# A change to a kernel

A Trainium2 kernel in raw Bass. Each change is traced through the code before it is run; then its result is given, and at the end why.

## The inputs

From the reference program:

~~~python
kernel_name = 'mk_xattn_ffn_d1_seqx_r8_f7d4ae'
~~~

The reference program's inputs, by name, type and shape:

~~~text
x: float32 [64, 128, 128]
ctx_1024: float32 [64, 120, 128]
fside_1x1xSxS2_0: float32 [1, 1, 128, 120]
L0_xattn_Wq: float32 [1024, 128]
L0_xattn_Wk: float32 [1024, 128]
L0_xattn_Wv: float32 [1024, 128]
L0_xattn_Wp: float32 [128, 1024]
L0_ffn_gate_w: float32 [8, 128]
L0_ffn_w_gate: float32 [8, 512, 128]
L0_ffn_w_up: float32 [8, 512, 128]
L0_ffn_w_down: float32 [8, 128, 512]
~~~

## The kernel

This version passes the check below. Parts that the changes do not touch are left out, as marked.

~~~python
from contextlib import ExitStack
import concourse.bass as bass
from concourse import mybir
ALU = mybir.AluOpType
ACT = mybir.ActivationFunctionType
AX = mybir.AxisListType.X
F32 = mybir.dt.float32
F16 = mybir.dt.float16
U32 = mybir.dt.uint32
EPS = 1e-5
WSCALE = 16.0
FRONT = 5
DRAIN = 3
def cross_attention_moe_kernel(nc, x, ctx_t, bias, wqkv_t, wp_t, gate_t, ffn_w, out):
    S, B, D = x.shape
    K = ctx_t.shape[2]
    HD = wqkv_t.shape[1] // 3
    PAIRS = wp_t.shape[1]
    H = 2 * PAIRS
    DH = HD // H
    GROUPS = 4
    GH = H // GROUPS
    GP = PAIRS // GROUPS
    E = gate_t.shape[1]
    I = ffn_w.shape[1] // (3 * E)
    CAP = S // E * 2
    WCH = ffn_w.shape[1] // B
    SCORE = float(D) ** -0.5 / (WSCALE * WSCALE)
    assert S == 128 and D == 128 and DH == 64 and B % 16 == 0 and CAP == 32
    QK = GP * (S + K)
    OW = DH + 1
    with ExitStack() as ctx:
# ... lines 33 to 41 left out
        logits = sb("logits", [S, B, E], F32)
# ... lines 43 to 50 left out
def attention(nc, v):
    x, ctx_t, bias, wqkv_t, wp_t, gate_t, ffn_w = (v[n] for n in (
        "x", "ctx_t", "bias", "wqkv_t", "wp_t", "gate_t", "ffn_w"))
    S, B, D, K, HD, H, DH, E = (v[n] for n in ("S", "B", "D", "K", "HD", "H", "DH", "E"))
    PAIRS, GROUPS, GH, GP, WCH, SCORE, QK, OW = (v[n] for n in (
        "PAIRS", "GROUPS", "GH", "GP", "WCH", "SCORE", "QK", "OW"))
    x_sb, xg_hi, xg_lo, ffn_hi, ffn_lo, logits, ident, iota, gate_sb = (v[n] for n in (
        "x_sb", "xg_hi", "xg_lo", "ffn_hi", "ffn_lo", "logits", "ident", "iota", "gate_sb"))
    with ExitStack() as ctx:
# ... lines 60 to 68 left out
        wp_sb = sb("wp_sb", [2 * DH, PAIRS, D], F32)
        bias_sb = sb("bias_sb", [S, K], F32)
        half = sb("half", [128, 2], F32)
        ctx_f = two("ctx_f", [D, K], F32)
        ctx_hi = two("ctx_hi", [D, K], F16)
        ctx_lo = two("ctx_lo", [D, K], F16)
# ... lines 75 to 82 left out
        xT_hi = two("xT_hi", [D, S], F16)
        xT_lo = two("xT_lo", [D, S], F16)
        x2T = sb("x2T", [D, S], F32)
        qk_hi = two("qk_hi", [128, GROUPS, QK], F16)
        qk_lo = two("qk_lo", [128, GROUPS, QK], F16)
        v_hi = two("v_hi", [128, H, OW], F16)
        v_lo = two("v_lo", [128, H, DH], F16)
        neg = two("neg", [S, GH, K], F32)
        negmax = two("negmax", [S, GH], F32)
        probs = two("probs", [S, GH, K], F32)
        pT_hi = two("pT_hi", [128, GH, S], F16)
        pT_lo = two("pT_lo", [128, GH, S], F16)
        rsum = sb("rsum", [S, GH], F32)
        o_sb = two("o_sb", [S, GH, DH], F32)
        oT = two("oT", [2 * DH, GP, S], F32)
        w_f = sb("w_f", [D, 3 * HD], F32)
        bk_s = [bank("bk_s0"), bank("bk_s1")]
        bk_t, bk_a, bk_b, bk_o, bk_x, bk_y = (bank(n) for n in (
            "bk_t", "bk_a", "bk_b", "bk_o", "bk_x", "bk_y"))
# ... lines 102 to 110 left out
        xT_written, x2T_written = sem("xT_written"), sem("x2T_written")
        xT_hi_ready, xT_lo_ready, x2T_ready = sem("xT_hi_ready"), sem("xT_lo_ready"), sem("x2T_ready")
        qk_written, qk_hi_ready, qk_lo_ready = sem("qk_written"), sem("qk_hi_ready"), sem("qk_lo_ready")
        v_written, v_hi_ready, v_lo_ready = sem("v_written"), sem("v_hi_ready"), sem("v_lo_ready")
        scores_written, neg_ready, probs_ready = sem("scores_written"), sem("neg_ready"), sem("probs_ready")
        pT_written, pT_hi_ready, pT_lo_ready = sem("pT_written"), sem("pT_hi_ready"), sem("pT_lo_ready")
        pv_written, o_ready = sem("pv_written"), sem("o_ready")
        oT_written, oT_ready = sem("oT_written"), sem("oT_ready")
        proj_written, x1_ready = sem("proj_written"), sem("x1_ready")
        logits_written, logits_ready = sem("logits_written"), sem("logits_ready")
        first, last = -1, B + DRAIN
        loop_end = B - 1
        assert (loop_end - FRONT) % 2 == 0
        def live(b):
            return not isinstance(b, int) or 0 <= b < B
        def upto(count):
            return min(count, B) if isinstance(count, int) else count
        def some(count):
            return not isinstance(count, int) or count > 0
        def alone(eng):
            eng.nop(nofuse=True)
        def slots(eng, slot, end=last, loop_end=loop_end, first=first):
# ... lines 133 to 139 left out
        def behind(t, g, k):
            return t - 1 + (g - k) // GROUPS, (g - k) % GROUPS
        block = ctx.enter_context(nc.Block())
        @block.sync
        def _(sp):
            def slot(t, par):
# ... lines 146 to 150 left out
                sp.dma_start(ctx_f[par][:, :], ctx_t[:, t, :]).then_inc(loaded, 16)
# ... lines 152 to 154 left out
                sp.dma_start(wst[par][:, :], src).then_inc(loaded, 16)
            slots(sp, slot, end=B, first=0)
        @block.gpsimd
        def _(pool):
# ... lines 159 to 162 left out
            for i in range(2):
                pool.memset(v_hi[i][:, :, DH:OW], 1.0).then_inc(const_ready, 1)
# ... lines 165 to 170 left out
            def split(src, hi, lo, done):
                pool.tensor_copy(hi, src).then_inc(pool_chain, 1)
                return lambda: pool.tensor_tensor(lo, src, hi, ALU.subtract).then_inc(done, 1)
            def slot(t, par):
# ... lines 175 to 184 left out
                if live(t + 1):
                    pool.wait_ge(loaded, (t + 2) * 48)
                    if some(4 * t):
                        pool.wait_ge(v_written, 4 * t)
                    i = (par + 1) % 2
# ... lines 190 to 192 left out
                    pool.tensor_tensor(ctx_lo[i][:, :], ctx_f[i][:, :], ctx_hi[i][:, :],
                                       ALU.subtract).then_inc(ctx_ready, 1)
                if live(t):
# ... lines 196 to 198 left out
                    pool.tensor_scalar(wsc[:, :], wst[par][:, :], WSCALE, None, ALU.mult).then_inc(pool_chain, 1)
                    pool.wait_ge(pool_chain, c[2])
                    at = bass.ds(t * WCH, WCH) if not isinstance(t, int) else slice(t * WCH, (t + 1) * WCH)
                    alone(pool)
                    pool.tensor_copy(ffn_hi[:, at], wsc[:, :]).then_inc(pool_chain, 1)
                    pool.wait_ge(pool_chain, c[3])
                    pool.tensor_tensor(ffn_lo[:, at], wsc[:, :], ffn_hi[:, at], ALU.subtract).then_inc(ffnw_ready, 1)
                if live(t - 3):
                    pool.wait_ge(xn2_ready, t - 2)
                    alone(pool)
                    pool.tensor_copy(xg_hi[:, t - 3, :], xn2[:, :]).then_inc(pool_chain, 1)
                    pool.wait_ge(pool_chain, c[4])
                    pool.tensor_tensor(xg_lo[:, t - 3, :], xn2[:, :], xg_hi[:, t - 3, :],
                                       ALU.subtract).then_inc(xg_ready, 1)
            def chain(t):
                def before(t, lag, each):
                    return each * (t - lag) if not isinstance(t, int) else each * min(max(t - lag, 0), B)
                c = 1 + before(t, -1, 1) if not isinstance(t, int) else 1 + (t + 1)
                c = c + before(t, -1, 1) + before(t, 0, 2) + before(t, 3, 1)
                out = [c + 1]
                for part, k in ((t + 1, 1), (t, 2), (t - 3, 1)):
                    for _ in range(k):
                        out.append(out[-1] + (1 if live(part) else 0))
                return out
            slots(pool, slot)
        @block.scalar
        def _(act):
            act.dma_start(w_f[:, :], wqkv_t).then_inc(loaded_w, 16)
            act.dma_start(bias_sb[:, :], bias).then_inc(loaded_b, 16)
            act.dma_start(wp_sb[:, :, :], wp_t).then_inc(loaded_b, 16)
            act.dma_start(gate_sb[:, :], gate_t).then_inc(loaded_b, 16)
            act.wait_ge(loaded_w, 16)
# ... lines 231 to 236 stand in the diff
                    if some(4 * b1 + g1 - 1):
# ... lines 238 to 243 stand in the diff
                        act.wait_ge(pT_written, n - 1)
                    for i in range(GH):
# ... lines 246 to 288 stand in the diff
            nc.vector.tensor_scalar(bias_sb[:, :], bias_sb[:, :], 1.0 / SCORE, None,
                                    ALU.mult).then_inc(bias_ready, 1)
            dve.wait_ge(w_hi_ready, 1)
            nc.vector.scalar_tensor_tensor(out=w_lo[:, :], in0=w_f[:, :], scalar=WSCALE, in1=w_hi[:, :],
                                           op0=ALU.mult, op1=ALU.subtract).then_inc(w_ready, 1)
            dve.wait_ge(bias_ready, 1)
            dve.wait_ge(const_ready, 7)
            def chain(t):
                if not isinstance(t, int):
                    return (t + 1) + (t - 3) + 4 * (t - 1) - 2
                part = lambda lag: min(max(t - lag, 0), B)
# ... lines 300 to 305 stand in the diff
                        dve.wait_ge(probs_ready, n - 1)
                    alone(dve)
                    for i in range(GH):
                        r = nc.vector.tensor_tensor_reduce(
                            out=neg[g % 2][:, i, :], in0=bk_s[i % 2][:, (i // 2) * K:(i // 2 + 1) * K],
                            in1=bias_sb[:, :], scale=-SCORE, scalar=3.0e38, op0=ALU.add, op1=ALU.min,
                            accum_out=negmax[g % 2][:, i:i + 1])
                    r.then_inc(neg_ready, 1)
                if g == 0 and live(t - 3):
                    dve.wait_ge(proj_written, 4 * (t - 3) + 4)
                    nc.vector.tensor_tensor(x_sb[:, t - 3, :], x_sb[:, t - 3, :], bk_y[:, 0:D],
                                            ALU.add).then_inc(x1_ready, 1)
                    dve.wait_ge(x1_ready, t - 2)
                    alone(dve)
                    nc.vector.bn_stats(stats[:, 1, :], x_sb[:, t - 3, :]).then_inc(dve_chain, 1)
                    c = c + 1
                if g == 0 and live(t + 1):
                    dve.wait_ge(loaded, (t + 2) * 48)
                    alone(dve)
                    nc.vector.bn_stats(stats[:, 0, :], x_sb[:, t + 1, :]).then_inc(dve_chain, 1)
                    c = c + 1
                if g == 0:
                    if some(c):
                        dve.wait_ge(dve_chain, c)
                    if some(t + 1):
                        dve.wait_ge(rstd_ready, t + 1)
                    parts = [k for k, b in ((0, t + 1), (1, t - 3)) if live(b)]
                    alone(dve)
# ... lines 334 to 339 stand in the diff
                    if some(4 * b1 + g1 - 1):
                        dve.wait_ge(pv_written, 4 * b1 + g1 - 1)
                    nc.vector.tensor_tensor(pT_lo[g1 % 2][0:K, :, :].rearrange("p a b -> p (a b)"), bk_t[0:K, :],
                                            pT_hi[g1 % 2][0:K, :, :].rearrange("p a b -> p (a b)"),
                                            ALU.subtract).then_inc(pT_lo_ready, 1)
                b2, g2 = behind(t, g, 2)
                if live(b2):
                    dve.wait_ge(pv_written, 4 * b2 + g2 + 1)
                    o = bk_o[:, 0:GH * OW].rearrange("p (a b) -> p a b", a=GH)
                    nc.vector.reciprocal(rsum[:, :], o[:, :, DH]).then_inc(dve_chain, 1)
                    c = c + 1
                    if some(c):
                        dve.wait_ge(dve_chain, c)
                    if some(4 * b2 + g2 - 1):
                        dve.wait_ge(oT_written, 4 * b2 + g2 - 1)
                    nc.vector.scalar_tensor_tensor(
# ... lines 356 to 374 stand in the diff
                        dve.wait_ge(xT_written, t + 1)
                        nc.vector.tensor_scalar(xn[:, :], x_sb[:, t + 1, :], mv[:, 0, 0:1], rstd[:, 0:1],
                                                ALU.subtract, ALU.mult).then_inc(xn_ready, 1)
                    if live(t - 3):
                        if some(t - 3):
                            dve.wait_ge(x2T_written, t - 3)
                        if some(t - 3):
# ... lines 382 to 394 stand in the diff
                for g in range(GROUPS):
                    c = step(t, par, g, c)
            slots(dve, slot)
        @block.tensor
        def _(pe):
            pe.wait_ge(const_ready, 7)
            pe.wait_ge(loaded_b, 48)
            def product(out, lhs, rhs, **kw):
                (lh, ll), (rh, rl) = lhs, rhs
                nc.tensor.matmul(out, lh, rh, start=True, stop=False)
                nc.tensor.matmul(out, ll, rh, start=False, stop=False)
                return nc.tensor.matmul(out, lh, rl, start=False, stop=True)
            def step(t, par, g):
                n = 4 * (t - 1) + g
                if live(t - 1):
                    p1 = (par + 1) % 2
                    pe.wait_ge(qk_lo_ready, n + 1)
                    if some(n):
                        pe.wait_ge(neg_ready, n)
                    for j in range(GP):
                        for lo_q, lo_k in ((0, 0), (1, 0), (0, 1)):
                            for h in range(2):
                                r = slice(DH * h, DH * (h + 1))
                                q = (qk_hi, qk_lo)[lo_q][p1][r, g, j * S:(j + 1) * S]
                                k = (qk_hi, qk_lo)[lo_k][p1][r, g, GP * S + j * K:GP * S + (j + 1) * K]
                                m = nc.tensor.matmul(bk_s[h][:, j * K:(j + 1) * K], q, k,
                                                     start=lo_q + lo_k == 0, stop=lo_k == 1)
                    m.then_inc(scores_written, 1)
                b1, g1 = behind(t, g, 1)
                if live(b1):
# ... lines 425 to 427 left out
                    for i in range(GH):
                        m = nc.tensor.transpose(bk_t[0:K, i * S:(i + 1) * S], probs[g1 % 2][:, i, :], ident[:, :])
                    m.then_inc(pT_written, 1)
                b2, g2 = behind(t, g, 2)
                if live(b2):
                    p2 = (par + 1) % 2 if g >= 2 else par
                    pe.wait_ge(pT_lo_ready, 4 * b2 + g2 + 1)
                    pe.wait_ge(v_lo_ready, 4 * b2 + g2 + 1)
                    if some(4 * b2 + g2):
                        pe.wait_ge(o_ready, 4 * b2 + g2)
                    for i in range(GH):
                        h = GH * g2 + i
                        ph, pl = pT_hi[g2 % 2][0:K, i, :], pT_lo[g2 % 2][0:K, i, :]
                        nc.tensor.matmul(bk_o[:, i * OW:(i + 1) * OW], ph, v_hi[p2][0:K, h, :], start=True, stop=False)
                        nc.tensor.matmul(bk_o[:, i * OW:i * OW + DH], ph, v_lo[p2][0:K, h, :], start=False, stop=False)
                        m = nc.tensor.matmul(bk_o[:, i * OW:(i + 1) * OW], pl, v_hi[p2][0:K, h, :], start=False, stop=True)
                    m.then_inc(pv_written, 1)
                if live(t):
                    if g == 0:
                        if some(1):
                            pe.wait_ge(w_ready, 1)
                        pe.wait_ge(xT_lo_ready, t + 1)
                        pe.wait_ge(ctx_ready, t + 1)
                    if some(4 * t + g):
                        pe.wait_ge(qk_lo_ready, 4 * t + g)
                    xT = xT_hi[par][:, :], xT_lo[par][:, :]
                    cT = ctx_hi[par][:, :], ctx_lo[par][:, :]
                    for j in range(GP):
                        for base, at, wide, r in ((0, j * S, S, xT), (HD, GP * S + j * K, K, cT)):
                            c = base + 2 * DH * (GP * g + j)
                            w = w_hi[:, c:c + 2 * DH], w_lo[:, c:c + 2 * DH]
                            m = product(bk_a[:, at:at + wide], w, r)
                    m.then_inc(qk_written, 1)
                if g == 0:
                    if some(upto(t - 3)):
                        pe.wait_ge(logits_ready, upto(t - 3))
                if live(t):
                    if some(4 * t + g):
                        pe.wait_ge(v_lo_ready, 4 * t + g)
                if g == GROUPS - 1 and live(t - 3):
                    pe.wait_ge(x2T_ready, t - 2)
                    nc.tensor.matmul(bk_b[:, 256:256 + E], x2T[:, :], gate_sb[:, :],
                                     start=True, stop=True).then_inc(logits_written, 1)
                if live(t):
                    c = 2 * HD + GH * DH * g
                    product(bk_b[0:K, 0:GH * DH], cT, (w_hi[:, c:c + GH * DH], w_lo[:, c:c + GH * DH])
                            ).then_inc(v_written, 1)
                b3, g3 = behind(t, g, 3)
                if live(b3) or g == 2:
                    if live(b3) and some(4 * b3 + g3):
                        pe.wait_ge(oT_ready, 4 * b3 + g3)
                    if g == 3:
                        if live(t + 1) and some(t + 2):
                            pe.wait_ge(xT_lo_ready, t + 2)
                        if live(t - 3) and some(t - 2):
                            pe.wait_ge(x2T_ready, t - 2)
                    if g == 2:
                        if live(t) and some(t + 1):
                            pe.wait_ge(xT_lo_ready, t + 1)
                        if live(t - 3) and some(t - 3):
                            pe.wait_ge(x2T_ready, t - 3)
                        if live(t + 1):
                            pe.wait_ge(xn_ready, t + 2)
                            nc.tensor.transpose(bk_x[:, 256:384], xn[:, :], ident[:, :]).then_inc(xT_written, 1)
                        if live(t - 3):
                            pe.wait_ge(xn2_ready, t - 2)
                            nc.tensor.transpose(bk_x[:, 384:512], xn2[:, :], ident[:, :]).then_inc(x2T_written, 1)
                if live(b3):
                    pe.wait_ge(o_ready, 4 * b3 + g3 + 1)
                    for j in range(GP):
                        m = nc.tensor.transpose(bk_x[:, j * S:(j + 1) * S],
                                                o_sb[g3 % 2][:, 2 * j:2 * j + 2, :].rearrange("p a b -> p (a b)"),
                                                ident[:, :])
                    m.then_inc(oT_written, 1)
                b4, g4 = behind(t, g, 4)
                if live(b4):
                    pe.wait_ge(oT_ready, 4 * b4 + g4 + 1)
                    if g4 == 0:
                        if some(b4):
                            pe.wait_ge(x1_ready, b4)
                    for j in range(GP):
                        m = nc.tensor.matmul(bk_y[:, 0:D], oT[g4 % 2][:, j, :], wp_sb[:, GP * g4 + j, :],
                                             start=(g4 == 0 and j == 0), stop=(g4 == GROUPS - 1 and j == GP - 1))
                    m.then_inc(proj_written, 1)
            slots(pe, lambda t, par: [step(t, par, g) for g in range(GROUPS)])
def routing(nc, v):
    S, B, E, CAP, WSCALE_ = v["S"], v["B"], v["E"], v["CAP"], WSCALE
    logits, ident, pick, gain, sem = (v[n] for n in ("logits", "ident", "pick", "gain", "sem"))
    R = B // 16
    with ExitStack() as ctx:
# ... lines 518 to 547 left out
        def _(dve):
# ... lines 549 to 555 left out
            done(nc.vector.tensor_reduce(top[:, :], logits[:, :, :], AX, ALU.max))
            nc.vector.tensor_tensor(shifted[:, :, :], logits[:, :, :], over_experts(top[:, :]),
                                    ALU.subtract).then_inc(shifted_ready, 1)
# ... lines 559 to 587 left out
def experts(nc, v):
    S, B, D, E, I, CAP = (v[n] for n in ("S", "B", "D", "E", "I", "CAP"))
# ... lines 590 to 596 left out
    with ExitStack() as ctx:
# ... lines 598 to 601 left out
        def bank(name, dt=F32):
# ... lines 603 to 614 left out
        bk_y, bk_c, bk_x = bank("bk_y2"), bank("bk_c"), bank("bk_x2")
        bk_h = bank("bk_h")
        bk_q = (bk_c, bk_y, bk_h, bk_x)
# ... lines 618 to 626 left out
        def some(count):
            return not isinstance(count, int) or count > 0
# ... lines 629 to 632 left out
        def rounds(eng, step, combine):
            def one(r, gather, scatter):
                for e in range(2):
                    step(r, e, e, gather)
                    if scatter and e == 0:
                        combine(r - 1)
                with eng.Fori(2, E - 1, 2) as e:
                    step(r, e, 0, gather)
                    step(r, e + 1, 1, gather)
# ... lines 642 to 647 left out
        def quad_of(e, odd):
            if isinstance(e, int):
                return e // 2
            return (e - odd) // 2
# ... lines 652 to 659 left out
        def _(pe):
# ... lines 661 to 666 left out
            def turn(r1, m, e):
                a = 4 * r1 + m
                pe.wait_ge(hot_t_ready, a + 1)
                if some(a):
                    pe.wait_ge(hot_ready, a)
                scattered(r1, e)
                for e in range(E):
                    t = nc.tensor.transpose(bk_h16[:, e * 128:(e + 1) * 128], hot_t[:, e, :], ident_h[:, :])
                t.then_inc(hot_written, 1)
            def gather(r1, m, q, e):
                a = 4 * (4 * r1 + m) + q
                pe.wait_ge(hot_ready, 4 * r1 + m + 1)
                if some(a):
                    pe.wait_ge(x_in_ready, a)
                scattered(r1, e)
                rhs = hot[:, :, q * CAP:(q + 1) * CAP]
                b = 16 * r1 + 4 * m + q
                nc.tensor.matmul(bk_x[:, 0:E * CAP], xg_hi[:, b, :], rhs, start=True, stop=True)
                nc.tensor.matmul(bk_x[:, E * CAP:2 * E * CAP], xg_lo[:, b, :], rhs,
                                 start=True, stop=True).then_inc(gather_written, 1)
            def quad(m):
                turn(0, m, 0)
                for q in range(4):
                    gather(0, m, q, 0)
            def projections(r, e, n, ic):
                k = IC * n + ic
                if ic == 0:
                    pe.wait_ge(x_in_ready, 16 * (r + 1))
                par = r % 2
                for bk, written, free, base in ((bk_g, gate_written, silu_ready, 0), (bk_u, up_written, hid_f_ready, UP)):
                    if some(k - 1):
                        pe.wait_ge(free, k - 1)
                    at = bass.ds(base + e * I + ic * 128, 128)
                    o = bk[ic % 2][:, :]
                    hi, lo = x_in[:, par, 0, e, :], x_in[:, par, 1, e, :]
                    nc.tensor.matmul(o, ffn_hi[:, at], hi, start=True, stop=False)
                    nc.tensor.matmul(o, ffn_lo[:, at], hi, start=False, stop=False)
                    nc.tensor.matmul(o, ffn_hi[:, at], lo, start=False, stop=True).then_inc(written, 1)
            def down(n, e, par):
                pe.wait_ge(hid_lo_ready, IC * (n + 1))
                if some(n):
                    pe.wait_ge(y_f_ready, n)
                for m in range(M):
                    for ic in range(IC):
                        at = bass.ds(DOWN + e * I + ic * D, D)
                        o = bk_y[:, m * D:(m + 1) * D]
                        hh, hl = (hid[i][par][:, ic, m * 128:(m + 1) * 128] for i in range(2))
                        nc.tensor.matmul(o, hh, ffn_hi[:, at], start=ic == 0, stop=False)
                        nc.tensor.matmul(o, hl, ffn_hi[:, at], start=False, stop=False)
                        t = nc.tensor.matmul(o, hh, ffn_lo[:, at], start=False, stop=ic == IC - 1)
                t.then_inc(down_written, 1)
            def step(r, e, odd, with_gather):
                n = E * r + e
                m = quad_of(e, odd)
                projections(r, e, n, 0)
# ... lines 722 to 729 stand in the diff
                        if some(M * r):
# ... lines 731 to 738 stand in the diff
                pe.wait_ge(y_f_ready, E * (r + 1))
                if not isinstance(r, int) or r < R - 1:
                    if not isinstance(r, int) or r + 2 < R:
                        pe.wait_ge(x_in_ready, 16 * (r + 2) + 1)
                        pe.wait_ge(hot_ready, 4 * (r + 2) + 1)
                    else:
                        pe.wait_ge(x_in_ready, 16 * R)
                        pe.wait_ge(hot_ready, 4 * R)
                pe.wait_ge(back_ready, M * (r + 1))
                for m in range(M):
                    for e in range(E):
                        for i in range(2):
                            for q in range(4):
                                rows = slice(32 * q, 32 * (q + 1))
                                t = nc.tensor.matmul(bk_q[q][:, m * D:(m + 1) * D], back[rows, m, e, :],
                                                     y[i][rows, e, m, :], start=e + i == 0,
                                                     stop=(e == E - 1 and i == 1))
                t.then_inc(scatter_written, 1)
            each_quad(pe, quad)
            rounds(pe, step, combine)
            down(E * R - 1, E - 1, 1)
            combine(R - 1)
        @block.scalar
        def _(act):
            def x_in_part(r1, m, q):
                a = 4 * (4 * r1 + m) + q
                act.wait_ge(gather_written, a + 1)
                if some(IC * E * (r1 - 1)):
                    act.wait_ge(up_written, IC * E * (r1 - 1))
                for i in range(2):
                    c = nc.scalar.copy(x_in[:, r1 % 2, i, :, bass.ds(m * 128 + q * CAP, CAP)],
                                       bk_x[:, i * E * CAP:(i + 1) * E * CAP].rearrange("p (a b) -> p a b", a=E))
                c.then_inc(x_in_ready, 1)
            def quad(m):
                for q in range(4):
                    x_in_part(0, m, q)
            def gate(n, ic):
                k = IC * n + ic
                act.wait_ge(gate_written, k + 1)
                if some(k - 1):
                    act.wait_ge(hid_f_ready, k - 1)
                nc.scalar.activation(silu[ic % 2][:, :], bk_g[ic % 2][:, :], ACT.Silu,
                                     scale=1.0 / WSCALE).then_inc(silu_ready, 1)
            def hid_hi(n, ic, par):
                k = IC * n + ic
                act.wait_ge(hid_f_ready, k + 1)
                nc.scalar.copy(hid[0][par][:, ic, :], hid_f[ic % 2][:, :]).then_inc(hid_hi_ready, 1)
            def y_hi(n, e):
                act.wait_ge(y_f_ready, n + 1)
                nc.scalar.copy(y[0][:, e, :, :].rearrange("p a b -> p (a b)"), y_f[:, :]).then_inc(y_hi_ready, 1)
            def step(r, e, odd, with_gather):
# ... lines 790 to 805 stand in the diff
                    if isinstance(e, int) and e == 1 or not isinstance(e, int):
# ... lines 807 to 812 stand in the diff
            rounds(act, step, lambda r: None)
            hid_hi(E * R - 1, IC - 1, 1)
            y_hi(E * R - 1, E - 1)
        @block.gpsimd
        def _(pool):
            pool.tensor_copy(ident_h[:, :], ident[:, :]).then_inc(ident_ready, 1)
            def hid_lo(n, ic, par):
                k = IC * n + ic
                pool.wait_ge(hid_hi_ready, k + 1)
                nc.gpsimd.tensor_tensor(hid[1][par][:, ic, :], hid_f[ic % 2][:, :], hid[0][par][:, ic, :],
                                        ALU.subtract).then_inc(hid_lo_ready, 1)
            def y_lo(n, e):
                pool.wait_ge(y_hi_ready, n + 1)
                part = [y[i][:, e, :, :].rearrange("p a b -> p (a b)") for i in range(2)]
                nc.gpsimd.tensor_tensor(part[1], y_f[:, :], part[0], ALU.subtract).then_inc(y_lo_ready, 1)
            def step(r, e, odd, with_gather):
                n = E * r + e
                first = isinstance(n, int) and n == 0
                if not first:
                    hid_lo(n - 1, IC - 1, 1 - odd)
                for ic in range(2):
                    hid_lo(n, ic, odd)
                if not first:
                    y_lo(n - 1, e - 1 if not isinstance(e, int) or e > 0 else E - 1)
                hid_lo(n, 2, odd)
            rounds(pool, step, lambda r: None)
            hid_lo(E * R - 1, IC - 1, 1)
            y_lo(E * R - 1, E - 1)
        @block.vector
        def _(dve):
# ... lines 843 to 850 left out
                    dve.wait_ge(hot_written, a)
                one_hot(hot_t[:, :, :], a).then_inc(hot_t_ready, 1)
            def hot_columns(r1, m):
                a = 4 * r1 + m
                dve.wait_ge(hot_written, a + 1)
                if some(4 * a):
                    dve.wait_ge(gather_written, 4 * a)
                nc.vector.tensor_copy(hot[:, :, :].rearrange("p a b -> p (a b)"),
                                      bk_h[:, :].bitcast(F16)).then_inc(hot_ready, 1)
            def quad(m):
                hot_rows(0, m)
                hot_columns(0, m)
            def hidden(n, ic):
                k = IC * n + ic
                dve.wait_ge(silu_ready, k + 1)
                dve.wait_ge(up_written, k + 1)
                if some(k - 1):
                    dve.wait_ge(hid_lo_ready, k - 1)
                nc.vector.tensor_tensor(hid_f[ic % 2][:, :], bk_u[ic % 2][:, :], silu[ic % 2][:, :],
                                        ALU.mult).then_inc(hid_f_ready, 1)
            def gated(n, r, e):
                dve.wait_ge(down_written, n + 1)
                if some(n):
                    dve.wait_ge(y_lo_ready, n)
                nc.vector.tensor_tensor(
                    y_f[:, :].rearrange("p (a b) -> p a b", a=M), bk_y[:, :].rearrange("p (a b) -> p a b", a=M),
                    gain[:, bass.ds(M * r, M), e].rearrange("p (a b) -> p a b", b=1).to_broadcast([128, M, D]),
                    ALU.mult).then_inc(y_f_ready, 1)
# ... lines 879 to 895 stand in the diff
                        dve.wait_ge(scatter_written, r)
                    one_hot(back[:, m, :, :], M * r + m).then_inc(back_ready, 1)
                hidden(n, 3)
            def combine(r):
                dve.wait_ge(scatter_written, r + 1)
                for q in range(4):
                    at = x_sb[:, bass.ds(16 * r, 16), :].rearrange("p (a b) d -> p a b d", b=4)[:, :, q, :]
                    nc.vector.scalar_tensor_tensor(
                        out=at, in0=bk_q[q][:, :].rearrange("p (a b) -> p a b", a=M), scalar=1.0 / WSCALE,
                        in1=at, op0=ALU.mult, op1=ALU.add).then_inc(out_ready, 1)
            each_quad(dve, quad)
            rounds(dve, step, combine)
            gated(E * R - 1, R - 1, E - 1)
            combine(R - 1)
def kernel(x, ctx_1024, fside_1x1xSxS2_0, L0_xattn_Wq, L0_xattn_Wk, L0_xattn_Wv, L0_xattn_Wp,
           L0_ffn_gate_w, L0_ffn_w_gate, L0_ffn_w_up, L0_ffn_w_down):
    import numpy as np
    import concourse.bacc as bacc
    from concourse.bass_utils import run_bass_kernel_spmd
    x, context, bias = (np.asarray(a) for a in (x, ctx_1024, fside_1x1xSxS2_0))
    wq, wk, wv, wp = (np.asarray(a) for a in (L0_xattn_Wq, L0_xattn_Wk, L0_xattn_Wv, L0_xattn_Wp))
    gate_w, w_gate, w_up, w_down = (np.asarray(a) for a in (
        L0_ffn_gate_w, L0_ffn_w_gate, L0_ffn_w_up, L0_ffn_w_down))
    d, e, i = x.shape[2], w_gate.shape[0], w_gate.shape[1]
    arrays = {
        "x": x.transpose(1, 0, 2),
        "ctx_t": context.transpose(2, 0, 1),
        "bias": bias[0, 0],
# ... lines 924 to 940 left out
~~~

## The check

Each version is built for the chip and then run in the instruction-level simulator with its race detector on. The run must end, and the outputs must be finite and agree with the reference within bounds. A version can fail by a data race, a semaphore race, a deadlock, NaN or inf, wrong values, a read of memory that it has not written, or a refusal by the build. The simulator fills memory that was never written with NaN and refuses most reads of bytes that still belong to an earlier tile.

## Change 1, to the kernel above

~~~diff
--- before.py
+++ after.py
@@ -231,6 +231,32 @@
             nc.scalar.activation(w_hi[:, :], w_f[:, :], ACT.Copy, scale=WSCALE).then_inc(w_hi_ready, 1)
             def step(t, par, g):
                 n = 4 * (t - 1) + g
+                tw, gw, pw = (t, g - 1, par) if g else (t - 1, GROUPS - 1, (par + 1) % 2)
+                if live(tw):
+                    act.wait_ge(qk_written, 4 * tw + gw + 1)
+                    if some(4 * (tw - 2) + gw + 1):
+                        act.wait_ge(scores_written, 4 * (tw - 2) + gw + 1)
+                    nc.scalar.copy(qk_hi[pw][:, gw, :], bk_a[:, 0:QK]).then_inc(qk_hi_ready, 1)
+                if gw == 2 and live(tw + 1):
+                    act.wait_ge(xT_written, tw + 2)
+                    if live(tw - 3):
+                        act.wait_ge(x2T_written, tw - 2)
+                    if live(behind(t, g, 4)[0]):
+                        act.wait_ge(oT_written, 4 * behind(t, g, 4)[0] + behind(t, g, 4)[1] + 1)
+                    if some(4 * tw):
+                        act.wait_ge(qk_written, 4 * tw)
+                    nc.scalar.copy(xT_hi[(pw + 1) % 2][:, :], bk_x[:, 256:384]).then_inc(xT_hi_ready, 1)
+                if gw == GROUPS - 1 and live(tw - 3):
+                    act.wait_ge(logits_written, tw - 2)
+                    if live(tw):
+                        act.wait_ge(v_written, 4 * tw + gw + 1)
+                    nc.scalar.copy(logits[:, tw - 3, :], bk_b[:, 256:256 + E]).then_inc(logits_ready, 1)
+                if live(tw):
+                    act.wait_ge(v_written, 4 * tw + gw + 1)
+                    if some(4 * (tw - 2) + gw + 1):
+                        act.wait_ge(pv_written, 4 * (tw - 2) + gw + 1)
+                    nc.scalar.copy(v_hi[pw][0:K, GH * gw:GH * (gw + 1), 0:DH],
+                                   bk_b[0:K, 0:GH * DH].rearrange("p (a b) -> p a b", a=GH)).then_inc(v_hi_ready, 1)
                 b1, g1 = behind(t, g, 1)
                 if live(b1):
                     act.wait_ge(pT_written, 4 * b1 + g1 + 1)
@@ -238,6 +264,18 @@
                         act.wait_ge(pv_written, 4 * b1 + g1 - 1)
                     nc.scalar.copy(pT_hi[g1 % 2][0:K, :, :].rearrange("p a b -> p (a b)"),
                                    bk_t[0:K, :]).then_inc(pT_hi_ready, 1)
+                b4, g4 = behind(t, g, 4)
+                if live(b4):
+                    act.wait_ge(oT_written, 4 * b4 + g4 + 1)
+                    if some(4 * b4 + g4 - 1):
+                        act.wait_ge(proj_written, 4 * b4 + g4 - 1)
+                    nc.scalar.copy(oT[g4 % 2][:, :, :].rearrange("p a b -> p (a b)"),
+                                   bk_x[:, 0:GP * S]).then_inc(oT_ready, 1)
+                if gw == 2 and live(tw - 3):
+                    act.wait_ge(x2T_written, tw - 2)
+                    if some(tw - 3):
+                        act.wait_ge(logits_written, tw - 3)
+                    nc.scalar.copy(x2T[:, :], bk_x[:, 384:512]).then_inc(x2T_ready, 1)
                 if live(t - 1):
                     act.wait_ge(neg_ready, n + 1)
                     if some(n - 1):
@@ -246,43 +284,8 @@
                         e = nc.scalar.activation(probs[g % 2][:, i, :], neg[g % 2][:, i, :], ACT.Exp,
                                                  bias=negmax[g % 2][:, i:i + 1], scale=-1.0)
                     e.then_inc(probs_ready, 1)
-                if live(t):
-                    act.wait_ge(qk_written, 4 * t + g + 1)
-                    if some(4 * (t - 2) + g + 1):
-                        act.wait_ge(scores_written, 4 * (t - 2) + g + 1)
-                    nc.scalar.copy(qk_hi[par][:, g, :], bk_a[:, 0:QK]).then_inc(qk_hi_ready, 1)
-                if g == GROUPS - 1 and live(t - 3):
-                    act.wait_ge(logits_written, t - 2)
-                    if live(t):
-                        act.wait_ge(v_written, 4 * t + g + 1)
-                    nc.scalar.copy(logits[:, t - 3, :], bk_b[:, 256:256 + E]).then_inc(logits_ready, 1)
-                if live(t):
-                    act.wait_ge(v_written, 4 * t + g + 1)
-                    if some(4 * (t - 2) + g + 1):
-                        act.wait_ge(pv_written, 4 * (t - 2) + g + 1)
-                    nc.scalar.copy(v_hi[par][0:K, GH * g:GH * (g + 1), 0:DH],
-                                   bk_b[0:K, 0:GH * DH].rearrange("p (a b) -> p a b", a=GH)).then_inc(v_hi_ready, 1)
-                b3, g3 = behind(t, g, 3)
-                if g == 2:
-                    if live(t + 1):
-                        act.wait_ge(xT_written, t + 2)
-                    if live(t - 3):
-                        act.wait_ge(x2T_written, t - 2)
-                if live(b3):
-                    act.wait_ge(oT_written, 4 * b3 + g3 + 1)
-                    if some(4 * b3 + g3 - 1):
-                        act.wait_ge(proj_written, 4 * b3 + g3 - 1)
-                    nc.scalar.copy(oT[g3 % 2][:, :, :].rearrange("p a b -> p (a b)"),
-                                   bk_x[:, 0:GP * S]).then_inc(oT_ready, 1)
-                if g == 2 and live(t - 3):
-                    if some(t - 3):
-                        act.wait_ge(logits_written, t - 3)
-                    nc.scalar.copy(x2T[:, :], bk_x[:, 384:512]).then_inc(x2T_ready, 1)
-                if g == 2 and live(t + 1):
-                    if some(4 * t):
-                        act.wait_ge(qk_written, 4 * t)
-                    nc.scalar.copy(xT_hi[(par + 1) % 2][:, :], bk_x[:, 256:384]).then_inc(xT_hi_ready, 1)
             slots(act, lambda t, par: [step(t, par, g) for g in range(GROUPS)])
+            step(last, last % 2, 0)
         @block.vector
         def _(dve):
             dve.wait_ge(loaded_b, 48)
@@ -300,6 +303,20 @@
                 return part(-1) + part(3) + max(min(4 * (t - 1) - 2, 4 * B), 0)
             def step(t, par, g, c):
                 n = 4 * (t - 1) + g
+                tw, gw, pw = (t, g - 1, par) if g else (t - 1, GROUPS - 1, (par + 1) % 2)
+                if live(tw):
+                    dve.wait_ge(qk_hi_ready, 4 * tw + gw + 1)
+                    if some(4 * (tw - 2) + gw + 1):
+                        dve.wait_ge(scores_written, 4 * (tw - 2) + gw + 1)
+                    nc.vector.tensor_tensor(qk_lo[pw][:, gw, :], bk_a[:, 0:QK], qk_hi[pw][:, gw, :],
+                                            ALU.subtract).then_inc(qk_lo_ready, 1)
+                if gw == 2 and live(tw + 1):
+                    dve.wait_ge(xT_hi_ready, tw + 2)
+                    if some(4 * tw):
+                        dve.wait_ge(qk_written, 4 * tw)
+                    i = (pw + 1) % 2
+                    nc.vector.tensor_tensor(xT_lo[i][:, :], bk_x[:, 256:384], xT_hi[i][:, :],
+                                            ALU.subtract).then_inc(xT_lo_ready, 1)
                 if live(t - 1):
                     dve.wait_ge(scores_written, n + 1)
                     if some(n - 1):
@@ -334,6 +351,14 @@
                     for k in parts:
                         a = nc.vector.bn_aggr(mv[:, k, :], stats[:, k, :])
                     a.then_inc(stats_ready, 1)
+                if live(tw):
+                    dve.wait_ge(v_hi_ready, 4 * tw + gw + 1)
+                    if some(4 * (tw - 2) + gw + 1):
+                        dve.wait_ge(pv_written, 4 * (tw - 2) + gw + 1)
+                    nc.vector.tensor_tensor(v_lo[pw][0:K, GH * gw:GH * (gw + 1), :],
+                                            bk_b[0:K, 0:GH * DH].rearrange("p (a b) -> p a b", a=GH),
+                                            v_hi[pw][0:K, GH * gw:GH * (gw + 1), 0:DH],
+                                            ALU.subtract).then_inc(v_lo_ready, 1)
                 b1, g1 = behind(t, g, 1)
                 if live(b1):
                     dve.wait_ge(pT_hi_ready, 4 * b1 + g1 + 1)
@@ -356,19 +381,6 @@
                         out=o_sb[g2 % 2][:, :, :], in0=o[:, :, 0:DH], scalar=1.0 / WSCALE,
                         in1=rsum[:, :].rearrange("p (a b) -> p a b", b=1).to_broadcast([S, GH, DH]),
                         op0=ALU.mult, op1=ALU.mult).then_inc(o_ready, 1)
-                if live(t):
-                    dve.wait_ge(qk_hi_ready, 4 * t + g + 1)
-                    if some(4 * (t - 2) + g + 1):
-                        dve.wait_ge(scores_written, 4 * (t - 2) + g + 1)
-                    nc.vector.tensor_tensor(qk_lo[par][:, g, :], bk_a[:, 0:QK], qk_hi[par][:, g, :],
-                                            ALU.subtract).then_inc(qk_lo_ready, 1)
-                    dve.wait_ge(v_hi_ready, 4 * t + g + 1)
-                    if some(4 * (t - 2) + g + 1):
-                        dve.wait_ge(pv_written, 4 * (t - 2) + g + 1)
-                    nc.vector.tensor_tensor(v_lo[par][0:K, GH * g:GH * (g + 1), :],
-                                            bk_b[0:K, 0:GH * DH].rearrange("p (a b) -> p a b", a=GH),
-                                            v_hi[par][0:K, GH * g:GH * (g + 1), 0:DH],
-                                            ALU.subtract).then_inc(v_lo_ready, 1)
                 if g == 1:
                     dve.wait_ge(rstd_ready, t + 2)
                     if live(t + 1):
@@ -382,13 +394,6 @@
                             dve.wait_ge(xg_ready, t - 3)
                         nc.vector.tensor_scalar(xn2[:, :], x_sb[:, t - 3, :], mv[:, 1, 0:1], rstd[:, 1:2],
                                                 ALU.subtract, ALU.mult).then_inc(xn2_ready, 1)
-                if g == 2 and live(t + 1):
-                    dve.wait_ge(xT_hi_ready, t + 2)
-                    if some(4 * t):
-                        dve.wait_ge(qk_written, 4 * t)
-                    i = (par + 1) % 2
-                    nc.vector.tensor_tensor(xT_lo[i][:, :], bk_x[:, 256:384], xT_hi[i][:, :],
-                                            ALU.subtract).then_inc(xT_lo_ready, 1)
                 return c
             def slot(t, par):
                 c = chain(t)
@@ -722,8 +727,8 @@
                 if with_gather and odd:
                     gather(r + 1, m, 1, e)
                 projections(r, e, n, 1)
-                if with_gather:
-                    gather(r + 1, m, 2, e) if odd else turn(r + 1, m, e)
+                if with_gather and odd:
+                    gather(r + 1, m, 2, e)
                 if not (isinstance(n, int) and n == 0):
                     before = e - 1 if not isinstance(e, int) or e > 0 else E - 1
                     if isinstance(e, int) and e == 1 or not isinstance(e, int):
@@ -731,8 +736,10 @@
                             pe.wait_ge(out_ready, M * r)
                     down(n - 1, before, 1 - odd)
                 if with_gather:
-                    gather(r + 1, m, 3 if odd else 0, e)
+                    gather(r + 1, m, 3, e) if odd else turn(r + 1, m, e)
                 projections(r, e, n, 2)
+                if with_gather and not odd:
+                    gather(r + 1, m, 0, e)
                 projections(r, e, n, 3)
             def combine(r):
                 pe.wait_ge(y_lo_ready, E * (r + 1))
@@ -790,16 +797,16 @@
                 n = E * r + e
                 m = quad_of(e, odd)
                 first = isinstance(n, int) and n == 0
-                gate(n, 0)
                 if not first:
                     hid_hi(n - 1, IC - 1, 1 - odd)
+                gate(n, 0)
                 if with_gather and odd:
                     x_in_part(r + 1, m, 1)
                 gate(n, 1)
                 hid_hi(n, 0, odd)
-                if with_gather:
-                    for q in (2, 3) if odd else (0,):
-                        x_in_part(r + 1, m, q)
+                if with_gather and odd:
+                    x_in_part(r + 1, m, 2)
+                    x_in_part(r + 1, m, 3)
                 gate(n, 2)
                 hid_hi(n, 1, odd)
                 if not first:
@@ -807,6 +814,8 @@
                         if some(r):
                             act.wait_ge(scatter_written, r)
                     y_hi(n - 1, e - 1 if not isinstance(e, int) or e > 0 else E - 1)
+                if with_gather and not odd:
+                    x_in_part(r + 1, m, 0)
                 gate(n, 3)
                 hid_hi(n, 2, odd)
             each_quad(act, quad)
@@ -879,17 +888,17 @@
             def step(r, e, odd, with_gather):
                 n = E * r + e
                 m = quad_of(e, odd)
+                hidden(n, 0)
                 if with_gather and not odd:
                     hot_rows(r + 1, m)
-                hidden(n, 0)
                 hidden(n, 1)
-                if with_gather and not odd:
-                    hot_columns(r + 1, m)
                 if not (isinstance(n, int) and n == 0):
                     if isinstance(e, int) and e == 0:
                         gated(n - 1, r - 1, E - 1)
                     else:
                         gated(n - 1, r, e - 1)
+                if with_gather and not odd:
+                    hot_columns(r + 1, m)
                 hidden(n, 2)
                 if odd:
                     if some(r):
~~~

### Trace

1. The diff, hunk by hunk.
- ACT step, top: copies for (tw, gw), one group behind (t, g): qk_hi from bk_a, xT_hi from bk_x, logits and v_hi from bk_b.
- ACT, after pT_hi: oT for `behind(t, g, 4)` and x2T, both from bk_x. The old blocks go; `step(last, last % 2, 0)` is appended.
- DVE, top: qk_lo and xT_lo for (tw, gw); v_lo after the statistics. The old blocks go.
- Expert PE: `turn` moves after `down`, and even gather 0 moves between projections 2 and 3.
- Expert ACT: hid_hi(n-1) precedes gate 0, and even x_in_part 0 moves after y_hi.
- Expert DVE: hidden 0 precedes hot_rows; hot_columns follows gated.

2. Index check. At t=-1, g=3: tw=-1, gw=2, so xT_hi for slice 0 goes to `xT_hi[(pw + 1) % 2]`, with pw=1 giving buffer 0. At t=0, g=1: qk_hi(0,0) waits qk_written 1. At t=5, g=0: tw=4, gw=3, pw is the other parity, qk_written 20 and scores_written 12. At t=B, g=0 the last qk and v groups (B-1,3) are copied. These match the producers' counts.

3. Does the end lose a logits copy? PE writes logits B-1 at t=B+2, g=3. ACT copies it when tw=B+2, gw=3, hence at (B+3, 0), which is the appended `step(last, last % 2, 0)`. Its other parts are dead: t-1=B+2, b1=B+1 and b4=B+1 are outside range. The body of `slots` is left out; with an exclusive end this closes the count.

4. Does the one-group lag close a cycle with PE? At (t,3), scores need qk_lo_ready 4(t-1)+4, made at DVE (t,0). The pT transposes need exp from ACT (t,2); their exact waits are left out. qk(t,3) needs qk_lo_ready 4t+3, made first in DVE (t,3) from ACT's first copy. Logits need `x2T_ready, t - 2`; ACT makes x2T after pT_hi(t-1,2), whose transpose PE issued earlier in the same step. v(t,3) needs v_lo_ready 4t+3, and DVE reaches v_lo after neg, whose scores are already issued. No PE instruction needs a value that depends on that instruction, so no cycle appears.

5. oT: PE b3 at (t,3) waits `oT_ready, 4 * b3 + g3`, namely group 4(t-1), meaning (t-2,3) has been copied. ACT makes it at (t,3) with b4=(t-2,3), after proj_written 4(t-2)+2 from PE (t,2). PE's b4 projection at (t,3) waits 4(t-2)+4, the same copy. No cycle here either.

6. PE writes against bk_x readers. At (t,2) PE writes xT, x2T and oT(t-2,3). ACT at (t,3) waits xT_written t+2, x2T_written t-2 and oT_written 4(t-2)+4 before xT_hi, so all three writes have finished. PE's next bk_x write at (t,3) waits xT_lo_ready t+2, x2T_ready t-2 and oT_ready. PE and the readers are therefore ordered.

7. ACT and DVE on bk_x between themselves. ACT (t,3) runs xT_hi, then v_hi, pT_hi, then
`nc.scalar.copy(oT[g4 % 2]..., bk_x[:, 0:GP * S])` and `nc.scalar.copy(x2T[:, :], bk_x[:, 384:512])`.
DVE (t,3), released by xT_hi_ready t+2, runs xT_lo reading `bk_x[:, 256:384]`. Previously xT_hi came last of the three ACT reads, so xT_hi_ready also placed DVE behind oT and x2T. Does anything now order xT_lo against those two reads?

8. Take t=5. ACT after xT_hi waits v_written 23 (PE (5,2)), pT_written 19, pv_written 17, oT_written 16, proj_written 14, x2T_written 3 and logits_written 2. The proj and pv counts come from PE (5,2); x2T_written comes from (5,2). Only pT_written 19 comes from PE (5,3): that PE prefix has scores waiting qk_lo_ready 20 (DVE (5,0)) and neg_ready 19 (DVE (5,2)). Exp 18 is from ACT (5,2). None of the printed counts requires xT_lo_ready 7; PE's wait for 7 stands later, in its b3 part. The pT waits are left out, but the natural counts there are of the preceding group. In the other direction DVE waits only xT_hi_ready and qk_written 20 before xT_lo.

9. So ACT's oT and x2T reads and DVE's xT_lo read are unordered on all 128 partitions of one bank, from t=2 for oT and t=3 for x2T. The columns differ, but the Trainium skill's PSUM page says ScalarE-read with VectorE-read on one bank and quadrant collides even at disjoint columns. Nothing in program order covers it, since the engines differ.

10. bk_b and bk_a for the same fault: logits precedes v_hi on ACT, and v_lo waits v_hi_ready; PE's next v write waits v_lo_ready. qk_lo follows qk_hi_ready. bk_t keeps hi before lo. These close.

11. Expert reorder, even step. hot_rows needs no turn from this step; turn waits hot_t_ready after down(n-1). DVE gated(n-1) needs that down, then hot_columns needs hot_written. Projections 2 needs hid_f_ready 4n+1, projections 3 needs 4n+2; hidden 0 and 1 precede hot_columns. Gather 0 waits hot_ready before projections 3, and ACT's x_in_part 0 precedes gate 3. No cycle.

12. hid_hi(n-1,3) first waits hid_f_ready 4n, from the previous DVE step, which does not need gate(n,0). For combine(r-1), x_in_ready 16(r+1)+1 and hot_ready 4(r+1)+1 still arise within step e=0. The rounds' ordering holds.

13. Weighing: counts, ends and cycles close. One fault remains, the bk_x read pair of steps 7 to 9, exposed because xT_hi moved ahead of oT and x2T. It is unordered on every schedule, though whether the two overlap depends on timing, and it would be met early in attention. The forecast is a PSUM bank conflict between ACT and DVE; the remaining doubt is whether a pair of reads is counted.

Verdict before the run: it fails with a data race (chance of passing: 34 in 100).

### Result

The version failed with a data race.

~~~text
PsumBankConflict: PSUM bank conflict (core 0): Activation READ(bk_x) and the earlier DVE READ(bk_x) both use PSUM bank 6, partitions 0-31, and nothing orders them: the earlier instruction is DVE instruction #111 and engine Activation is only synchronized with DVE instructions through #107.
Prior Instruction I-1381 : DVE TensorTensor wait:S[qk_written]>=8 out=[dt.float16@xT_lo1_set:[[128, 128], [1, 128]]] in=[dt.float32@bk_x_set+256:[[512, 128], [1, 128]], dt.float16@xT_hi1_set:[[128, 128], [1, 128]]] op=AluOpType.subtract  update:S[xT_lo_ready]++1
Current Instruction I-611 : ACT TensorCopy wait:S[proj_written]>=2 out=[dt.float32@oT1_set:[[256, 128], [1, 256]]] in=[dt.float32@bk_x_set:[[512, 128], [1, 256]]]  update:S[oT_ready]++1
~~~

## Trying a fix

Steps 7 to 9 found this fault. The message shows it at (2,3): DVE xT_lo with qk_written 8 reads `bk_x+256`, while ACT oT(0,3) with proj_written 2 reads bk_x. ACT knows DVE only through #107, not #111. ACT needs xT_lo_ready t+2 before oT, which also covers x2T.

~~~diff
--- before.py
+++ after.py
@@ -270,4 +270,6 @@
                     if some(4 * b4 + g4 - 1):
                         act.wait_ge(proj_written, 4 * b4 + g4 - 1)
+                    if g == 3 and live(t + 1):
+                        act.wait_ge(xT_lo_ready, t + 2)
                     nc.scalar.copy(oT[g4 % 2][:, :, :].rearrange("p a b -> p (a b)"),
                                    bk_x[:, 0:GP * S]).then_inc(oT_ready, 1)
~~~

At (t,3) ACT has issued qk_hi and xT_hi before the new wait, and DVE reaches xT_lo without oT or x2T of that step, so no cycle appears. The x2T read follows oT on ACT whenever an xT_lo read is live. Other groups are ordered through PE's wait on xT_lo_ready. The remaining risk is a fault in the moved expert code or in left-out waits, hidden by this early stop. Chance of passing: 84 in 100.

The patched version passed the check.

The run confirms that the added `xT_lo_ready` wait orders DVE's xT_lo read before ACT's oT and x2T reads, and that no later fault was hidden; the patched version was not run on a chip. The patch cures the fault and keeps the early xT_hi copy. It gives up the overlap of those reads and holds back ACT's later work in that step. The printed code shows no other place to mend.

## Why change 1 failed

The rule comes from the Trainium skill's PSUM page: a ScalarE read and a VectorE read of one bank and quadrant collide even at disjoint columns, raising status 1004 and mostly returning wrong data. Before the change, xT_hi was the last of ACT's three bk_x reads, so `xT_hi_ready` also placed oT and x2T before xT_lo. A chip would be harmed whenever the two reads overlap (not run).

The trace in hindsight. The forecast was right, by the true cause. Steps 7 to 9 decided it, and step 9's "from t=2 for oT" is the reported pair.

Step 5 is false in "after proj_written 4(t-2)+2 from PE (t,2)": that count belongs to group (t-2,1), which PE projects at (t,1). Step 8 repeats it in "The proj and pv counts come from PE (5,2)": pv 17 does, but proj 14 is group (3,1), from PE (5,1). Neither affects the finding.

The doubt in step 13, whether two reads count, is settled: they do. Step 8 left the pT transposes' unseen waits to their "natural counts", and step 3 assumed an exclusive end in `slots`. The message bears out the missing order at t=2, g=3. The pass of the patched version agrees with the steps that found no cycle and no fault in the end or the expert reorder.

To carry over. When an instruction whose semaphore releases another engine is moved ahead of its own engine's other accesses to a PSUM bank, check what still orders those accesses against the released one. This holds for reads against reads too, and at disjoint columns, wherever the two share a 32-partition quadrant of the bank.
